# A change to a kernel

A Trainium2 kernel in raw Bass. Each change is traced through the code before it is run; then its result is given, and at the end why.

## The inputs

The reference program's inputs, by name, type and shape:

~~~text
x: float32 [4096, 128]
adj: float32 [4096, 4096]
L0_gnn_W1: float32 [64, 128]
L0_gnn_W2: float32 [64, 64]
L0_gnn_W3: float32 [64, 128]
L0_gnn_U1: float32 [2, 128, 128]
L0_gnn_U2: float32 [2, 128, 128]
L0_gnn_ln_g: float32 [128]
L0_gnn_ln_b: float32 [128]
~~~

## The kernel

This version passes the check below. Parts that the changes do not touch are left out, as marked.

~~~python
import math
from contextlib import ExitStack
import concourse.bass as bass
from concourse import mybir
FP32 = mybir.dt.float32
FP32R = mybir.dt.float32r
BF16 = mybir.dt.bfloat16
INT32 = mybir.dt.int32
ALU = mybir.AluOpType
ACT = mybir.ActivationFunctionType
AX = mybir.AxisListType
def gnn_kernel(
# ... lines 13 to 25 left out
):
    N, D = x.shape
    DA = w1.shape[0]
    STEPS = u1T.shape[1]
    P = 128
    T = N // P
    BI = adjT.shape[3]
    NB = N // BI
    TB = BI // P
    JT = N // P
    UNIT = 1024
    NU = N // UNIT
    UB = TB * NU
    MU = JT // 2
# ... lines 40 to 45 left out
    RING = 4
    JQ = JT // 8
    PARTS = JT // JQ
# ... lines 49 to 70 left out
    with ctx:
# ... lines 72 to 75 left out
        def sem(name):
            return ctx.enter_context(nc.semaphore(name))
# ... lines 78 to 83 left out
        xn = sb("xn", [P, T, D])
# ... lines 85 to 87 left out
        xaT = sb("xaT", [D, N])
        kA = sb("kA", [P, N], FP32R)
        kB = sb("kB", [DA + 2, N], FP32R)
        mq = sb("mq", [P, 2, 2, BI], FP32R)
        qA, qB = mq[:, 0, 0, :], mq[:, 0, 1, :]
        adj_in = sb("adj_in", [P, RING, JQ, BI])
# ... lines 94 to 99 left out
        t1 = sb("t1", [P, TB, D])
        t2 = sb("t2", [P, TB, D])
        wq = sb("wq", [D, P])
        wk = sb("wk", [D, P])
        w1_sb = sb("w1_sb", [DA, D])
        w2T_sb = sb("w2T_sb", [DA, DA])
        u_sb = sb("u_sb", [D, 2, STEPS, D])
        gain = sb("gain", [P, D])
        shift = sb("shift", [P, D])
        ident = sb("ident", [P, P])
        ones = sb("ones", [P, P])
        before = sb("before", [P, P])
# ... lines 112 to 206 left out
        rowexp = adj_in[:].rearrange("p (h r) a b -> p h (r a b)", h=2)
        first_exp = xa[:].rearrange("p t d -> p (t d)")
        natural = adj_in[:].rearrange("p (h r) a b -> p h (r a b)", h=2)
        flowT = z[:].rearrange("p t d -> p (t d)")
        NAT = N // 4
        NAT_LAG = 6
        ZT = TB // 2
        rest_in = ebuf[:, 0:N // UNIT, :].rearrange("p a b -> p (a b)").rearrange("p (k c e) -> p c k e", k=8, c=N // CHUNK)
        spare = xf[:].rearrange("p (a t) d -> p a (t d)", a=N // UNIT)
# ... lines 216 to 221 left out
        rest = ebuf[:, 0:N // UNIT, :].rearrange("p a b -> p (a b)")
        psL = [pb(f"psL{b}", [P, UNIT]) for b in range(3)]
        psO = pb("psO", [P, BI])
        psT = pb("psT", [P, TB, D])
        psQ = psT[:].rearrange("p t d -> p (t d)")
        psS = psQ
# ... lines 228 to 233 stand in the diff
        chain_p = sem("chain_p")
        w_ps, w_sb = sem("w_ps"), sem("w_sb")
        chain_v = sem("chain_v")
        stats_v = sem("stats_v")
# ... lines 238 to 245 stand in the diff
            names += ["listed", "cut_out", "counted"]
            names += ["h_gid", "h_x", "h_ref", "h_xt", "h_xts", "h_q", "h_qhi", "h_qlo",
# ... lines 248 to 250 left out
            if s == 0:
                names += ["h_l", "h_exp", "h_done", "m_l_ps", "m_exp_done"]
                names += ["r_n_ps", "r_n_sb", "m_n_ps", "m_y_sb", "m_yt_ps", "m_yt_sb", "xa_out"]
                names += ["sum_act", "sum_dve", "xf_scaled"]
            else:
# ... lines 256 to 268 stand in the diff
            return 1 if k == units - 1 and units % 3 == 1 else k % 3
        def user_before(k, units):
            before = [b for b in range(-units, k) if buffer(b % units, units) == buffer(k, units)]
            return before[-1]
# ... lines 273 to 283 stand in the diff
            end = flow_window(a)[1]
            fitting = [unit for unit in range(end + 1, NB * UB) if 4 <= unit % UB <= 8]
            return fitting[0] if fitting else None
# ... lines 287 to 292 stand in the diff
                for u in range(MU):
# ... lines 294 to 308 left out
        def features(s):
            return xn if s == 0 else xa
        def flows(s):
# ... lines 312 to 319 stand in the diff
            sp.wait_ge(ready, 1)
            for s in range(STEPS):
                sp.dma_start(list_dram[s].rearrange("(p t) c -> p (t c)", p=P), fresh[:]).then_inc(wiped, 16)
            for s in range(STEPS):
                g = S[s]
                def rank_store(i):
# ... lines 326 to 328 left out
                    with nc.allow_non_contiguous_dma(reason="cuts go out in row order"):
                        sp.dma_start(cut_dram[s][bass.ds(i * BI, BI), :].rearrange("(t p) o -> p (t o)", p=P),
# ... lines 331 to 334 left out
                        for dst, src in ((norm_dram, norm), (top_dram, top_exp)):
                            sp.dma_start(dst[s].rearrange("(p t) o -> p (t o)", p=P)[:, rows],
                                         src[:, rows]).then_inc(over, 16)
                def rank_loads(i, first, ended):
                    for r in range(PARTS):
                        if r == 1 and ended is not None:
                            rank_store(ended)
                        if not (first and r < RING):
                            sp.wait_ge(g["adj_used"], i * PARTS + r - RING + 1)
                        elif s > 0:
                            sp.wait_ge(S[0]["sum_act"], 2 * (T - 1 + r // 2))
                            sp.wait_ge(S[0]["sum_dve"], 2 * (T - 1 + r // 2))
                        sp.dma_start(adj_in[:, r % RING], adjT[i, :, r * JQ:(r + 1) * JQ, :]).then_inc(g["adj_in"][r % RING], 16)
                def flow_load(n):
                    if n >= RING:
                        sp.wait_ge(g["adj_used"], n - RING + 1)
                    sp.dma_start(adj_in[:, n % RING], adjT[n // PARTS, :, bass.ds(n % PARTS * JQ, JQ), :]).then_inc(g["adj_in"][n % RING], 16)
                if s == 0:
# ... lines 353 to 361 left out
                    for dst in (ref_dram, top_dram[1]):
                        sp.dma_start(dst.rearrange("(p t) o -> p (t o)", p=P), ones[:, 0:T]).then_inc(S[1]["cut_late"], 16)
# ... lines 364 to 372 left out
                def mix_loads(i, first):
# ... lines 374 to 376 left out
                    sp.dma_start(cutA[DA:DA + 1, :], rows).then_inc(g["cut_in"], 16)
                    sp.dma_start(cutA[DA + 1:DA + 2, :], rows).then_inc(g["cut_in"], 16)
                    sp.dma_start(cutB[DA + 1:DA + 2, :], rows).then_inc(g["cut_in"], 16)
                if s == 0:
# ... lines 381 to 394 left out
                    sp.wait_ge(g["adj_used"], NB * PARTS)
# ... lines 396 to 403 left out
                else:
# ... lines 405 to 415 left out
                    def result_store(r, i):
                        sp.wait_ge(g["res_sb"], r * NB + i + 1)
                        sp.dma_start(out[i * BI:(i + 1) * BI, :].rearrange("(t p) d -> p t d", p=P),
                                     t1[:]).then_inc(stored, 16)
# ... lines 420 to 430 left out
        def _(pool):
            n = 0
            def link(ins):
                nonlocal n
                n += 1
                ins.then_inc(pool_c, 1)
                pool.wait_ge(pool_c, n)
# ... lines 438 to 455 left out
            link(nc.gpsimd.iota(sign[DA:DA + 2, :], pattern=[[0, 1]], base=1, channel_multiplier=-2,
                                allow_small_or_imprecise_dtypes=True))
            link(nc.gpsimd.memset(power[:], -0.5))
            pool.sem_inc(ready, 1)
# ... lines 460 to 469 stand in the diff
                        last = nc.gpsimd.tensor_tensor(square, square, ident[:], ALU.add)
                        last.then_inc(g["self_in"], 1)
                def add_x(i, h):
                    pool.wait_ge(g["r_zo_sb"], 2 * i + h + 1)
                    pool.sem_inc(met, 1)
                    rows = slice(i * TB + h * ZT, i * TB + (h + 1) * ZT)
                    nc.gpsimd.tensor_tensor(t2[:, 0:ZT, :], t2[:, 0:ZT, :], xn[:, rows, :], ALU.add).then_inc(g["r_zx_sb"], 1)
# ... lines 477 to 515 left out
                else:
                    add_self(0)
                    pool.wait_ge(S[s - 1]["xa_out"], 16 * NB)
# ... lines 519 to 578 left out
                else:
# ... lines 580 to 601 left out
                    def add_rows(r, i):
                        pool.wait_ge(g["centred"], r * NB + i + 1)
                        pool.sem_inc(met, 1)
                        chained(nc.gpsimd.tensor_tensor(t1[:], t1[:], gain[:].unsqueeze(1).to_broadcast([P, TB, D]), ALU.mult))
                        chained(nc.gpsimd.tensor_tensor(t1[:], t1[:], shift[:].unsqueeze(1).to_broadcast([P, TB, D]), ALU.add))
# ... lines 607 to 613 stand in the diff
                    with pool.Fori(0, sweeps) as r:
                        pool.sem_clear(chain_p)
# ... lines 616 to 628 left out
        def _(pe):
            pe.wait_ge(loaded_first, 16 * LOADS_FIRST)
            nc.tensor.matmul(psQ[:, 0:DA], w1_sb[:], w2T_sb[:], start=True, stop=True).then_inc(w_ps, 1)
            pe.wait_ge(w_sb, 1)
            pe.wait_ge(ready, 2)
# ... lines 634 to 648 stand in the diff
                        c = (i * TB + t) * P
                        last = nc.tensor.transpose(psT[:, t, :], flowT[:, c:c + P], ident[:])
                    last.then_inc(g["r_n_ps"], 1)
                def z_terms(i, h):
# ... lines 653 to 655 left out
                    for e in range(ZT):
# ... lines 657 to 660 left out
                        last = nc.tensor.matmul(psT[:, 2 * e + 1, :], xaT[:, c:c + P], u_sb[:, 1, 0, :], start=True, stop=True)
# ... lines 662 to 672 left out
                def rank_q(i):
                    nc.tensor.matmul(psQ, wq[:], xaT[:, cols(i)], start=True, stop=True).then_inc(g["r_q_ps"], 1)
# ... lines 675 to 681 stand in the diff
                                            start=(j == 0), stop=(j == JT - 1))
                    if j % JQ == JQ - 1:
                        last.then_inc(g["adj_used"], 1)
                def rank_block(i, prev, more, turn):
                    def adj_with(k):
# ... lines 687 to 694 stand in the diff
                            pe.wait_ge(g["r_q_lo2"], i + 1)
                        for u in range(NU):
                            k = t * NU + u
                            if k == UB - 2 and more:
                                if prev is not None:
                                    pe.wait_ge(g["st_tally"], prev + 1)
# ... lines 701 to 706 stand in the diff
                                nc.tensor.matmul(o, qA[:, t * P:(t + 1) * P], kA[:, c:c + BI], start=True, stop=False)
                                last = nc.tensor.matmul(o, qB[0:DA + 2, t * P:(t + 1) * P], kB[0:DA + 2, c:c + BI],
                                                        start=False, stop=True)
                            last.then_inc(g["r_l_ps"], 1)
                            if prev is not None:
                                if k == slot(2, UB):
                                    pe.wait_ge(g["r_q_lo2"], i + 1)
                                if s == 0 and i * UB + k in ROWS_AT:
                                    to_rows(ROWS_AT[i * UB + k])
                                if s > 0 and k == slot(3, UB):
                                    z_terms(prev, 0)
                                if s > 0 and k == slot(8, UB):
                                    z_terms(prev, 1)
                                if k == slot(12, UB):
# ... lines 721 to 723 left out
                                    else:
                                        pe.wait_ge(g["r_z_sb"], 2 * prev + 2)
# ... lines 726 to 731 stand in the diff
                                    adj_part(a, j)
                            else:
                                if k == 1:
                                    if prev is not None:
                                        pe.wait_ge(g["r_o_sb"], i)
                                    else:
                                        pe.wait_ge(S[0]["xf_scaled"], NB)
                                for j in adj_with(k):
                                    adj_part(i, j)
                def tile_rows(r, c):
                    pe.wait_ge(g["h_x"], r * (PT * 16) + (c + 1) * 16)
                    nc.tensor.transpose(psT[:, 0, :], xgs[:, tile_slot(c), :], ident[:]).then_inc(g["h_xt"], 1)
                def tile_q(r, c):
                    pe.wait_ge(g["h_xts"], r * PT + c + 1)
                    nc.tensor.matmul(psQ[:, 0:P], wq[:], xgT[:], start=True, stop=True).then_inc(g["h_q"], 1)
                def tile_logits(r, c, n, bank):
                    if n == 0:
                        pe.wait_ge(g["h_qlo"], r * PT + c + 1)
                    for hb in range(2):
                        cc = (n * 2 + hb) * BI
                        o = psL[bank][:, hb * BI:(hb + 1) * BI]
                        nc.tensor.matmul(o, hqA, kA[:, cc:cc + BI], start=True, stop=False)
                        last = nc.tensor.matmul(o, hqB[0:DA + 2, :], kB[0:DA + 2, cc:cc + BI], start=False, stop=True)
                    last.then_inc(g["slot_full"], 1)
                def ranks(i):
# ... lines 757 to 766 stand in the diff
                    for j in range(0, RING * JQ // 2):
                        adj_part(FLOWS, j)
# ... lines 769 to 778 left out
                if s == 0:
                    to_rows(FLOWS - 1)
                    for j in range(RING * JQ // 2, RING * JQ):
                        adj_part(FLOWS, j)
# ... lines 783 to 786 left out
                if s == 0:
                    tiles = pe.value_load(count[0:1, 0:1], min_val=1, max_val=T)
                    def prepare_q(n):
# ... lines 790 to 792 left out
                        nc.tensor.matmul(psQ[:, 0:P], wq[:], oT[:, 0:P], start=True, stop=True).then_inc(g["h_q"], 1)
# ... lines 794 to 804 left out
                    pe.wait_ge(g["r_n_sb"], FLOWS)
# ... lines 806 to 823 left out
                    def mix_q(i):
                        nc.tensor.matmul(psQ, wq[:], xaT[:, cols(i)], start=True, stop=True).then_inc(g["m_q_ps"], 1)
                    def mix_block(i, prev, more):
                        def logits(u):
                            if not (prev is None and user_before(u, MU) < 0):
                                pe.wait_ge(g["m_exp_done"], i * MU + user_before(u, MU) + 1)
                            for hb in range(2):
                                j = 2 * u + hb
                                o = psL[buffer(u, MU)][:, hb * BI:(hb + 1) * BI]
                                nc.tensor.matmul(o, kA[:, j * P:(j + 1) * P], mqA(i), start=True, stop=False)
                                last = nc.tensor.matmul(o, kB[:, j * P:(j + 1) * P], mqB(i, slice(0, DA + 2)),
# ... lines 835 to 837 left out
                        for u in range(MU):
                            logits(u)
                            if u >= LAG:
                                if u == LAG and prev is not None:
                                    pe.wait_ge(g["m_o_sb"], i)
                                weigh(i, u - LAG)
                            elif prev is not None:
                                weigh(prev, MU - LAG + u)
                            if prev is not None:
                                if u == slot(3, MU):
# ... lines 848 to 857 stand in the diff
                            j = 2 * u + hb
                            last = nc.tensor.matmul(psO[:], xs[:, j, :], ekept[:, u % 2, hb * BI:(hb + 1) * BI],
                                                    start=(j == 0), stop=(j == JT - 1))
                        last.then_inc(g["mixed"], 1)
                    LAG = 2
                    mix_q(0)
                    mix_block(0, None, True)
# ... lines 865 to 873 stand in the diff
                    sweeps = pe.value_load(count[0:1, 0:1], min_val=1, max_val=SWEEPS)
# ... lines 875 to 879 left out
                    def mix_q(r, i):
                        nc.tensor.matmul(psQ, wq[:], xaT[:, cols(i)], start=True, stop=True).then_inc(g["m_q_ps"], 1)
                    def mix_logits(r, i, u):
                        w = SLOT["mix", i * MU + u]
                        slot_free(r, w)
                        for hb in range(2):
                            j = 2 * u + hb
                            o = psL[w % 3][:, hb * BI:(hb + 1) * BI]
                            nc.tensor.matmul(o, kA[:, j * P:(j + 1) * P], mqA(i), start=True, stop=False)
                            last = nc.tensor.matmul(o, kB[:, j * P:(j + 1) * P], mqB(i, slice(0, DA + 2)),
# ... lines 890 to 941 left out
                    with pe.Fori(0, sweeps) as r:
                        pe.wait_ge(g["h_qlo"], r * PT + 2)
                        pe.wait_ge(g["h_read"], r * PT + 1)
                        mix_q(r, 0)
# ... lines 946 to 958 left out
        def _(act):
            act.wait_ge(w_ps, 1)
            nc.scalar.copy(wq[:, 0:DA], psQ[:, 0:DA])
            nc.scalar.copy(wq[:, DA:P], psQ[:, 0:DA]).then_inc(w_sb, 1)
# ... lines 963 to 973 stand in the diff
                def rank_o_copy(i):
                    act.wait_ge(g["adj_used"], i * PARTS + PARTS)
                    nc.scalar.copy(flowT[:, i * BI:(i + 1) * BI] if s == 0 else oT[:], psO[:]).then_inc(g["r_o_sb"], 1)
                def rows_copy(i):
                    act.wait_ge(g["r_n_ps"], i + 1)
                    nc.scalar.copy(xf[:, i * TB:(i + 1) * TB, :], psT[:]).then_inc(g["r_n_sb"], 1)
                def other_copy(i, h):
# ... lines 981 to 983 left out
                    nc.scalar.copy(t2[:, 0:ZT, :], z_pair[:, :, 1, :]).then_inc(g["r_zo_sb"], 1)
                def mix_o_copy(i):
                    act.wait_ge(g["mixed"], i * MU + MU)
                    nc.scalar.copy(oT[:], psO[:]).then_inc(g["m_o_sb"], 1)
                def xaT_copy(i):
                    act.wait_ge(g["m_yt_ps"], i + 1)
                    nc.scalar.copy(xaT[:, cols(i)], psQ).then_inc(g["m_yt_sb"], 1)
                def add_rows(i, n):
                    t, q = n // 4, n % 4
                    if q % 2 == 0:
                        act.wait_ge(g["nat_in"][t % 2], i * (TB * 8) + 16 * (t // 2 + 1))
                        piece = natural[:, t % 2, q * NAT:(q + 1) * NAT]
                        nc.scalar.activation(piece, piece, ACT.Copy,
                                             accum_out=rowsum[:, bass.ds(i * TB + t, 1), q]).then_inc(g["sum_act"], 1)
# ... lines 998 to 1005 left out
                def rank_block(i, prev, more, turn):
                    for t in range(TB):
                        for u in range(NU):
                            k = t * NU + u
                            if prev is not None and k == slot(4, UB):
                                stats_prob(prev)
                            act.wait_ge(g["umax"], i * UB + k + 1)
                            ps = psL[(turn + k) % 3]
                            nc.scalar.activation(ps[:], ps[:], ACT.Exp, bias=umax[:, bass.ds(i * UB + k, 1)],
                                                 scale=1.0, accum_out=usum[:, bass.ds(i * UB + k, 1)]).then_inc(g["r_exp_done"], 1)
                            if k == UB - 4 and more:
                                q_hi(g["r_q_ps"], g["r_q_hi"], i + 1, 0, TB - 1)
                            if s > 0 and k == UB - 2:
                                rank_o_copy(i)
                            if s == 0 and i * UB + k in OVER_AT:
                                rank_o_copy(OVER_AT[i * UB + k])
                            if k == UB - 1 and more:
                                q_hi(g["r_q_ps"], g["r_q_hi2"], i + 1, TB - 1, TB)
                            if s == 0 and i * UB + k - 1 in ROWS_AT:
                                rows_copy(ROWS_AT[i * UB + k - 1])
                            if prev is not None:
                                if s > 0 and k in (slot(3, UB), slot(8, UB)):
                                    other_copy(prev, 0 if k == slot(3, UB) else 1)
                                if k == slot(10, UB):
                                    stats_half(prev)
                def tile_rows_copy(r, c):
                    act.wait_ge(g["h_xt"], r * PT + c + 1)
                    nc.scalar.copy(xgT[:], psT[:, 0, :]).then_inc(g["h_xts"], 1)
                def tile_q_hi(r, c):
                    act.wait_ge(g["h_q"], r * PT + c + 1)
                    nc.scalar.copy(hqA, psQ[:, 0:P]).then_inc(g["h_qhi"], 1)
                def tile_exp(r, c, n, bank, ready_at):
                    if n == 0:
                        act.wait_ge(g["h_ref"], r * (PT * 32) + (c + 1) * 32)
                    act.wait_ge(g["slot_full"], ready_at)
                    st = tile_slot(c)
# ... lines 1042 to 1052 stand in the diff
                    for n in range(2):
                        tile_exp(0, 0, n, n % 3, n + 1)
# ... lines 1055 to 1059 left out
                if s == 0:
                    rows_copy(FLOWS - 1)
# ... lines 1062 to 1065 left out
                if s == 0:
                    tiles = act.value_load(count[0:1, 0:1], min_val=1, max_val=T)
                    def prepare_q(n):
                        act.wait_ge(g["h_xt"], n + 1)
                        nc.scalar.copy(oT[:, 0:P], psT[:, 0, :]).then_inc(g["h_xts"], 1)
                        act.wait_ge(g["h_q"], n + 1)
                        nc.scalar.copy(qA[:, 0:P], psQ[:, 0:P]).then_inc(g["h_qhi"], 1)
# ... lines 1073 to 1093 left out
                    def mix_block(i, prev, more):
                        for u in range(MU):
                            act.wait_ge(g["m_l_ps"], i * MU + u + 1)
                            if not (prev is None and u < 2):
                                act.wait_ge(g["masked"], i * MU + u - 1)
                            nc.scalar.activation(eraw[:, u % 2, :], psL[buffer(u, MU)][:], ACT.Exp).then_inc(g["m_exp_done"], 1)
                            if prev is not None and u == 1:
                                mix_o_copy(prev)
                            if prev is not None and u == slot(5, MU):
                                xaT_copy(prev)
                            if u >= NAT_LAG:
                                add_rows(i, u - NAT_LAG)
                            elif prev is not None:
# ... lines 1107 to 1112 stand in the diff
                    mix_q_hi(0)
                    mix_block(0, None, True)
# ... lines 1115 to 1124 stand in the diff
                        st = tile_slot(c)
                        act.wait_ge(g["h_mid"], r * PT + c + 1)
# ... lines 1127 to 1130 left out
                    def mix_exp(r, n):
# ... lines 1132 to 1135 left out
                        nc.scalar.activation(raw_unit(n), psL[w % 3][:], ACT.Exp).then_inc(g["slot_read"], 1)
                    def mix_o_copy(r, i):
                        act.wait_ge(g["mixed"], r * (NB * MU) + (i + 1) * MU)
                        nc.scalar.copy(oT[:], psO[:]).then_inc(g["m_o_sb"], 1)
                    def mix_q_hi(r, i):
                        act.wait_ge(g["m_q_ps"], r * NB + i + 1)
                        nc.scalar.copy(mqA(i), psQ).then_inc(g["m_q_hi"], 1)
                    def centre(r, i, ln):
                        act.wait_ge(g["rstd_sb"], r * (NB * 2) + i * 2 + ln + 1)
                        if ln == 0:
                            act.wait_ge(stored, r * (NB * 16) + i * 16 + 16)
                        for t in range(TB):
                            last = nc.scalar.activation(t1[:, t, :], (yn if ln == 0 else t1)[:, t, :], ACT.Identity,
                                                        bias=offset[:, t:t + 1], scale=rstd[:, t:t + 1])
                        last.then_inc(g["centred"] if ln == 0 else g["res_sb"], 1)
                    def sweep_block(r, i):
                        p, c = i // 2, i // 2 + 2
                        ahead = i % 2 == 0 and p < PAIRS - 2
                        for u in range(MU):
                            mix_exp(r, i * MU + u)
                            if u == 10 and i > 0:
                                centre(r, i - 1, 0)
                            if u == 15 and i > 0:
                                centre(r, i - 1, 1)
# ... lines 1160 to 1177 left out
                    with act.Fori(0, sweeps) as r:
                        mix_q_hi(r, 0)
# ... lines 1180 to 1192 stand in the diff
            sorting = [0]
# ... lines 1194 to 1197 left out
            def link(ins):
                linked[0] += 1
                ins.then_inc(chain_v, 1)
                dve.wait_ge(chain_v, linked[0])
            def arrived(sem_, value):
                dve.wait_ge(sem_, value)
                dve.sem_inc(chain_v, 1)
                linked[0] += 1
# ... lines 1206 to 1212 left out
            v.memset(t1[:], 1.0)
# ... lines 1214 to 1216 left out
            link(v.tensor_copy(kB[DA:DA + 2, :].rearrange("p (b c) -> p b c", c=BI),
                               t1[DA:DA + 2, :, :].rearrange("p t d -> p (t d)").unsqueeze(1).to_broadcast([2, NB, BI])))
            for s in range(STEPS):
                g = S[s]
                top, rel, prob, cum, keep = sorted_views(s)
                restart, TOP = restarts[s], TOPS[s]
                SORTS = 2 * TOP // 8
# ... lines 1224 to 1234 stand in the diff
                    dve.wait_ge(hi, i + 1)
                    c = slice(first * P, last * P)
                    v.tensor_tensor(qB[0:DA, c], psQ[0:DA, c], qA[0:DA, c].bitcast(FP32), ALU.subtract).then_inc(lo, 1)
# ... lines 1238 to 1251 left out
                def rel_step(i, n):
                    if n == 0:
                        return v.tensor_copy(mx[:], top[:, :, 0])
                    if n == 1:
                        return v.tensor_tensor(rel[:], top[:], bc(mx[:], TOP), ALU.subtract)
# ... lines 1257 to 1364 left out
                def tile_q_lo(r, c):
                    dve.wait_ge(g["h_qhi"], r * PT + c + 1)
                    v.tensor_tensor(hqB[0:DA, :], psQ[0:DA, 0:P], hqA[0:DA, :].bitcast(FP32), ALU.subtract).then_inc(g["h_qlo"], 1)
                def sort_over():
                    dve.wait_ge(sorted_v, sorting[0])
                def rank_block(i, prev, more, turn):
# ... lines 1371 to 1375 left out
                    for t in range(TB):
                        for u in range(NU):
# ... lines 1378 to 1385 left out
                            for c in range(CU):
# ... lines 1387 to 1398 left out
                                if prev is not None:
# ... lines 1400 to 1403 left out
                            if s > 0 and prev is not None and k in (slot(5, UB), slot(10, UB)):
                                z_rows(prev, 0 if k == slot(5, UB) else 1)
                            if u == NU - 1:
                                sort_over()
                                if t == 0 and prev is not None:
# ... lines 1409 to 1411 left out
                            if prev is not None and k == UB - 3:
# ... lines 1413 to 1416 left out
                            if k == UB - 3 and more:
# ... lines 1418 to 1430 stand in the diff
                    sort_step(TB - 1, n)
# ... lines 1432 to 1449 left out
                if s == 0:
                    tiles = dve.value_load(count[0:1, 0:1], min_val=1, max_val=T)
                    def prepare(n):
                        dve.wait_ge(g["h_qhi"], n + 1)
                        v.tensor_tensor(qB[0:DA, 0:P], psQ[0:DA, 0:P], qA[0:DA, 0:P].bitcast(FP32), ALU.subtract).then_inc(g["h_qlo"], 1)
# ... lines 1455 to 1591 left out
                    def add_rows(i, n):
                        t, q = n // 4, n % 4
                        if q % 2 == 1:
                            dve.wait_ge(g["nat_in"][t % 2], i * (TB * 8) + 16 * (t // 2 + 1))
                            v.tensor_reduce(rowsum[:, bass.ds(i * TB + t, 1), q], natural[:, t % 2, q * NAT:(q + 1) * NAT],
                                            AX.X, ALU.add).then_inc(g["sum_dve"], 1)
                    def scale_rows(i):
                        tiles_ = bass.ds(i * TB, TB)
                        dve.wait_ge(g["sum_act"], i * (2 * TB) + 2 * TB)
                        arrived(g["sum_dve"], i * (2 * TB) + 2 * TB)
# ... lines 1602 to 1604 left out
                        v.tensor_tensor(xf[:, tiles_, :], xf[:, tiles_, :], bc(rinv[:, tiles_], D), ALU.mult).then_inc(g["xf_scaled"], 1)
                    def mix_block(i, prev, more):
                        fresh_chain()
                        for u in range(MU):
                            dve.wait_ge(g["m_exp_done"], i * MU + u + 1)
                            if not (prev is None and u < 2):
# ... lines 1611 to 1613 left out
                            if prev is not None:
                                if u == slot(4, MU):
                                    attend_y(prev)
                                if u == NAT_LAG + 1:
                                    scale_rows(prev)
                            if u >= NAT_LAG:
                                add_rows(i, u - NAT_LAG)
                            elif prev is not None:
# ... lines 1622 to 1627 stand in the diff
                    mix_block(0, None, True)
# ... lines 1629 to 1637 stand in the diff
                    largest = top_sb[:, 0:NEXT]
                    factor = [math.exp(SPAN / 2 ** k) for k in range(FINE + 1)]
                    def tile_begin(r, c, exps_at):
                        st = tile_slot(c)
                        arrived(g["slot_read"], exps_at)
# ... lines 1643 to 1765 left out
                    def cut_rows(r, i):
# ... lines 1767 to 1770 left out
                        link(v.scalar_tensor_tensor(out=mqB(i, slice(DA, DA + 2)), in0=cuth[DA:DA + 2, :].bitcast(FP32), scalar=sign[DA:DA + 2, :],
                                                    in1=cutB[DA:DA + 2, :], op0=ALU.mult, op1=ALU.add))
# ... lines 1773 to 1780 left out
                    def spread(rows):
                        for t in range(TB):
                            last = v.bn_stats(parts[:, t, :], rows[:, t, :])
                        link(last)
                        for t in range(TB):
                            last = v.bn_aggr(moments[:, t, :], parts[:, t, :])
                        link(last)
                        v.tensor_scalar(nmean[:], moments[:, :, 0], -1.0, None, ALU.mult)
                        v.tensor_scalar(var[:], moments[:, :, 1], LN_EPS, None, ALU.add).then_inc(g["var_sb"], 1)
                    def z_add(r, i):
                        arrived(g["m_z_ps"], r * NB + i + 1)
                        link(v.tensor_tensor(t2[:], psT[:], bc(norm[:, i * TB:(i + 1) * TB], D), ALU.mult))
# ... lines 1793 to 1800 stand in the diff
                        if n == 8:
# ... lines 1802 to 1849 left out
                    link(v.memset(cutB[DA:DA + 1, :], 0.0))
# ... lines 1851 to 1861 left out
                    with dve.Fori(0, sweeps) as r:
# ... lines 1863 to 1865 left out
                        for i in range(NB):
# ... lines 1867 to 1874 stand in the diff
    import numpy as np
# ... lines 1876 to 1878 left out
    arrays = {
        "x": x,
        "xT": x.T,
        "adj": adj,
        "adjT": adj.reshape(n // BI, BI, n // 128, 128).transpose(0, 3, 2, 1),
        "w1": L0_gnn_W1,
        "w2T": L0_gnn_W2.T,
        "w3T": L0_gnn_W3.T,
# ... lines 1887 to 1901 left out
~~~

## The check

Each version is built for the chip and then run in the instruction-level simulator with its race detector on. The run must end, and the outputs must be finite and agree with the reference within bounds. A version can fail by a data race, a semaphore race, a deadlock, NaN or inf, wrong values, a read of memory that it has not written, or a refusal by the build. The simulator fills memory that was never written with NaN and refuses most reads of bytes that still belong to an earlier tile.

## Change 1, to the kernel above

~~~diff
--- before.py
+++ after.py
@@ -228,6 +228,7 @@
         z_pair = psT[:].rearrange("p (e w) d -> p e w d", w=2)
         loaded = sem("loaded")
         loaded_first = sem("loaded_first")
+        xt_in = [sem(f"xt_in{u}") for u in range(NU)]
         ready = sem("ready")
         pool_c = sem("pool_c")
         met = sem("met")
@@ -238,8 +239,11 @@
         sorted_v = sem("sorted_v")
         wiped = sem("wiped")
         stored = sem("stored")
+        adj_arrived = [sem(f"adj_in_{k}") for k in range(RING)]
+        def adj_loads(s, i, r):
+            return ((s * NB + i) * (PARTS // RING) + r // RING + 1) * 16
         def step_sems(s):
-            names = ["k_ps", "k_act", "k_dve"]
+            names = ["k_ps", "k_act", "k_dve", "k_pool"]
             names += ["r_q_ps", "r_q_hi", "r_q_lo", "r_q_hi2", "r_q_lo2", "r_l_ps", "r_exp_done", "r_o_sb"]
             names += ["umax", "adj_used", "self_in"]
             names += ["st_rel", "st_prob", "st_half", "st_ehalf", "st_hard", "st_cut", "st_before", "st_tally", "st_place"]
@@ -256,13 +260,13 @@
                 names += ["slot_full", "slot_read", "h_read", "cut_late"]
                 names += ["r_z_ps", "r_zo_sb", "r_zx_sb", "r_z_sb", "m_z_ps", "m_z_add", "var_sb", "rstd_sb", "centred", "normed", "res_sb"]
             signals = {name: sem(f"{name}{s}") for name in names}
-            signals["adj_in"] = [sem(f"adj_in{s}_{k}") for k in range(RING)]
+            signals["adj_in"] = adj_arrived
             if s == 0:
                 signals["nat_in"] = [sem(f"nat_in_{k}") for k in range(2)]
             return signals
         S = [step_sems(s) for s in range(STEPS)]
         block = ctx.enter_context(nc.Block())
-        LOADS_FIRST, LOADS = 5, 5
+        LOADS_FIRST, LOADS = 4, 5
         def cols(i, w=BI):
             return bass.ds(i * w, w)
         def buffer(k, units):
@@ -273,11 +277,15 @@
         def slot(k, units):
             return k * units // 16
         FLOWS = 6
+        FLOW_FROM = 3
         def flow_window(a):
-            return a * NB * UB // FLOWS, (a + 1) * NB * UB // FLOWS
+            units = NB * UB - FLOW_FROM
+            return FLOW_FROM + a * units // FLOWS, FLOW_FROM + (a + 1) * units // FLOWS
         def flow_parts(unit):
             a = next(b for b in range(FLOWS) if unit < flow_window(b)[1])
             first, end = flow_window(a)
+            if unit < first:
+                return a, range(0)
             before = max(unit - first - 1, 0) * JT // (end - first - 1)
             return a, range(before, max(unit - first, 0) * JT // (end - first - 1))
         def flow_rows(a):
@@ -287,6 +295,8 @@
         ROWS_AT = {flow_rows(a): a for a in range(FLOWS) if flow_rows(a) is not None}
         OVER_AT = {flow_window(a)[1] - 1: a for a in range(FLOWS)}
         assert len(ROWS_AT) == FLOWS - 1 and len(set(unit // UB for unit in ROWS_AT)) == FLOWS - 1
+        def k_bank(u):
+            return (0, 2, 1, 0)[u]
         def sweep_slots():
             order = []
             for i in range(NB):
@@ -312,8 +322,11 @@
             return xn if s == 0 else xf
         @block.sync
         def _(sp):
-            for dst, src in ((w1_sb[:], w1), (w2T_sb[:], w2T), (wk[:, 0:DA], w3T), (wk[:, DA:P], w3T), (xaT[:], xT)):
+            for dst, src in ((w1_sb[:], w1), (w2T_sb[:], w2T), (wk[:, 0:DA], w3T), (wk[:, DA:P], w3T)):
                 sp.dma_start(dst, src).then_inc(loaded_first, 16)
+            for u in range(NU):
+                sp.dma_start(xaT[:, u * UNIT:(u + 1) * UNIT], xT[:, u * UNIT:(u + 1) * UNIT]).then_inc(xt_in[u], 16)
+            sp.wait_ge(xt_in[1], 16)
             for dst, src in ((xn[:], x.rearrange("(t p) d -> p t d", p=P)), (u_sb[:, 0], u1T),
                              (u_sb[:, 1], u2T), (gain[:], ln_g), (shift[:], ln_b)):
                 sp.dma_start(dst, src).then_inc(loaded, 16)
@@ -460,10 +473,14 @@
             for s in range(STEPS):
                 g = S[s]
                 source = x if s == 0 else xa_dram
+                for u in range(NU):
+                    c = slice(u * UNIT, (u + 1) * UNIT)
+                    pool.wait_ge(g["k_act"], u + 1)
+                    nc.gpsimd.tensor_copy(kB[0:DA, c], kA[0:DA, c]).then_inc(g["k_pool"], 1)
                 if s == 0:
                     pool.wait_ge(wiped, 16 * STEPS)
                 def add_self(i):
-                    pool.wait_ge(g["adj_in"][i % RING], (i * (PARTS // RING) + i // RING) * 16 + 16)
+                    pool.wait_ge(g["adj_in"][i % RING], adj_loads(s, i, i))
                     pool.sem_inc(met, 1)
                     for t in range(TB):
                         square = adj_in[:, i % RING, t, t * P:(t + 1) * P]
@@ -607,7 +624,8 @@
                         nc.gpsimd.tensor_tensor(t1[:], t1[:], xn[:, i * TB:(i + 1) * TB, :], ALU.add).then_inc(g["normed"], 1)
                     def scaled(r, i):
                         spread_of(r, i, 0)
-                        add_rows(r, i)
+                        if i < NB - 1:
+                            add_rows(r, i)
                         spread_of(r, i, 1)
                     gather_tile(0, 1)
                     tile_store(0, 0)
@@ -634,15 +652,21 @@
             for s in range(STEPS):
                 g = S[s]
                 xs, fs = features(s), flows(s)
-                if s > 0:
-                    pe.wait_ge(S[s - 1]["m_yt_sb"], NB)
-                for u in range(NU):
-                    if u >= 3:
-                        pe.wait_ge(g["k_dve"], u - 2)
+                def k_unit(of, u):
                     for hb in range(2):
-                        last = nc.tensor.matmul(psL[u % 3][:, hb * BI:(hb + 1) * BI], wk[:],
+                        last = nc.tensor.matmul(psL[k_bank(u)][:, hb * BI:(hb + 1) * BI], wk[:],
                                                 xaT[:, (2 * u + hb) * BI:(2 * u + hb + 1) * BI], start=True, stop=True)
-                    last.then_inc(g["k_ps"], 1)
+                    last.then_inc(of["k_ps"], 1)
+                def first_q(of):
+                    nc.tensor.matmul(psQ, wq[:], xaT[:, cols(0)], start=True, stop=True).then_inc(of["r_q_ps"], 1)
+                if s == 0:
+                    for u in range(NU):
+                        pe.wait_ge(xt_in[u], 16)
+                        if u == NU - 1:
+                            pe.wait_ge(g["k_dve"], 1)
+                        k_unit(g, u)
+                        if u == 0:
+                            first_q(g)
                 def to_rows(i):
                     pe.wait_ge(g["r_o_sb"], i + 1)
                     for t in range(TB):
@@ -675,7 +699,7 @@
                 def adj_part(i, j):
                     r = j // JQ
                     if j % JQ == 0:
-                        pe.wait_ge(g["adj_in"][r % RING], (i * (PARTS // RING) + r // RING) * 16 + 16)
+                        pe.wait_ge(g["adj_in"][r % RING], adj_loads(s, i, r))
                         if r == i:
                             pe.wait_ge(g["self_in"], (i + 1) * TB)
                     last = nc.tensor.matmul(psO[:], fs[:, j, :], adj_in[:, r % RING, j % JQ, :],
@@ -687,8 +711,6 @@
                         counts = (0,) + (2,) * 8 + (3, 3) + (2,) * 5
                         assert len(counts) == UB and sum(counts) == JT
                         return range(sum(counts[:k]), sum(counts[:k + 1]))
-                    if prev is None:
-                        pe.wait_ge(loaded, 16 * LOADS)
                     pe.wait_ge(g["r_q_lo"], i + 1)
                     for t in range(TB):
                         if t == TB - 1:
@@ -701,6 +723,12 @@
                                 rank_q(i + 1)
                             if not (prev is None and k < 3):
                                 pe.wait_ge(g["r_exp_done"], i * UB + k - 2)
+                            if prev is None and k < NU:
+                                if s > 0 and k == 2:
+                                    pe.wait_ge(S[s - 1]["m_yt_sb"], NB)
+                                    k_unit(g, NU - 1)
+                                pe.wait_ge(g["k_dve"], NU - 1 if k < 2 else NU)
+                                pe.wait_ge(g["k_pool"], max(k + 1, NU - 1) if k < 2 else NU)
                             for hb in range(2):
                                 c = (u * 2 + hb) * BI
                                 o = psL[(turn + k) % 3][:, hb * BI:(hb + 1) * BI]
@@ -726,6 +754,8 @@
                                     ranks(prev)
                             if s == 0:
                                 a, flow = flow_parts(i * UB + k)
+                                if i * UB + k == FLOW_FROM:
+                                    pe.wait_ge(loaded, 16 * LOADS)
                                 if a > 0 and i * UB + k == flow_window(a)[0] + 1:
                                     pe.wait_ge(g["r_o_sb"], a)
                                 for j in flow:
@@ -757,10 +787,8 @@
                     pe.wait_ge(g["st_hard"], i + 1)
                     nc.tensor.matmul(psS[:, 0:TB], before[:], hard[:], start=True, stop=True)
                     nc.tensor.matmul(psS[:, TB:2 * TB], ones[:], hard[:], start=True, stop=True).then_inc(g["st_before"], 1)
-                rank_q(0)
-                pe.wait_ge(g["k_dve"], NU)
                 for i in range(NB):
-                    rank_block(i, i - 1 if i > 0 else None, i < NB - 1, i % 3)
+                    rank_block(i, i - 1 if i > 0 else None, i < NB - 1, (i + 1) % 3)
                 pe.wait_ge(g["st_tally"], NB - 1)
                 if s == 0:
                     pe.wait_ge(g["r_o_sb"], FLOWS)
@@ -848,10 +876,13 @@
                                     mix_to_rows(prev)
                                 if u == slot(5, MU):
                                     mix_back(prev)
-                            if u == slot(10, MU) and more:
+                            if u == slot(10, MU):
                                 if prev is not None:
                                     pe.wait_ge(g["m_yt_sb"], prev + 1)
-                                mix_q(i + 1)
+                                if more:
+                                    mix_q(i + 1)
+                                else:
+                                    first_q(S[s + 1])
                     def weigh(i, u):
                         pe.wait_ge(g["masked"], i * MU + u + 1)
                         for hb in range(2):
@@ -865,9 +896,14 @@
                     with pe.Fori(1, NB - 1) as i:
                         mix_block(i, i - 1, True)
                     mix_block(NB - 1, NB - 2, False)
-                    for u in range(MU - LAG, MU):
-                        weigh(NB - 1, u)
-                    pe.wait_ge(g["m_yt_sb"], NB - 1)
+                    k_unit(S[s + 1], 0)
+                    weigh(NB - 1, MU - 2)
+                    pe.wait_ge(g["m_exp_done"], NB * MU)
+                    k_unit(S[s + 1], 1)
+                    k_unit(S[s + 1], 2)
+                    weigh(NB - 1, MU - 1)
+                    assert LAG == 2
+                    pe.wait_ge(S[s + 1]["r_q_lo2"], 1)
                     mix_to_rows(NB - 1)
                     mix_back(NB - 1)
                 else:
@@ -963,11 +999,9 @@
             for s in range(STEPS):
                 g = S[s]
                 top, rel, prob, cum, keep = sorted_views(s)
-                for u in range(NU):
-                    c = slice(u * UNIT, (u + 1) * UNIT)
-                    act.wait_ge(g["k_ps"], u + 1)
-                    nc.scalar.copy(kA[:, c], psL[u % 3][:])
-                    nc.scalar.copy(kB[0:DA, c], psL[u % 3][0:DA, :]).then_inc(g["k_act"], 1)
+                def k_hi(of, u):
+                    act.wait_ge(of["k_ps"], u + 1)
+                    nc.scalar.copy(kA[:, u * UNIT:(u + 1) * UNIT], psL[k_bank(u)][:]).then_inc(of["k_act"], 1)
                 def q_hi(ps, sb_, i, first=0, last=TB):
                     act.wait_ge(ps, i + 1)
                     nc.scalar.copy(qA[:, first * P:last * P], psQ[:, first * P:last * P]).then_inc(sb_, 1)
@@ -1042,11 +1076,16 @@
                     nc.scalar.activation(rowexp[:, st, n * UNIT:(n + 1) * UNIT], psL[bank][:], ACT.Exp,
                                          bias=hrefs[:, st:st + 1], scale=1.0,
                                          accum_out=hsum[:, st, n:n + 1]).then_inc(g["slot_read"], 1)
-                q_hi(g["r_q_ps"], g["r_q_hi"], 0, 0, TB - 1)
-                act.wait_ge(g["r_q_lo"], 1)
-                q_hi(g["r_q_ps"], g["r_q_hi2"], 0, TB - 1, TB)
+                def first_q_hi(of):
+                    q_hi(of["r_q_ps"], of["r_q_hi"], 0, 0, TB - 1)
+                    q_hi(of["r_q_ps"], of["r_q_hi2"], 0, TB - 1, TB)
+                if s == 0:
+                    for u in range(NU):
+                        k_hi(g, u)
+                        if u == 0:
+                            first_q_hi(g)
                 for i in range(NB):
-                    rank_block(i, i - 1 if i > 0 else None, i < NB - 1, i % 3)
+                    rank_block(i, i - 1 if i > 0 else None, i < NB - 1, (i + 1) % 3)
                 if s > 0:
                     tile_rows_copy(0, 0)
                     tile_q_hi(0, 0)
@@ -1107,6 +1146,8 @@
                                 add_rows(prev, u - NAT_LAG + MU)
                             if more and u == slot(11, MU):
                                 mix_q_hi(i + 1)
+                            if not more and u == slot(11, MU):
+                                first_q_hi(S[s + 1])
                     def mix_q_hi(i):
                         act.wait_ge(g["m_q_ps"], i + 1)
                         nc.scalar.copy(mqA(i), psQ).then_inc(g["m_q_hi"], 1)
@@ -1115,10 +1156,14 @@
                     with act.Fori(1, NB - 1) as i:
                         mix_block(i, i - 1, True)
                     mix_block(NB - 1, NB - 2, False)
+                    for u in range(NU - 1):
+                        k_hi(S[s + 1], u)
                     mix_o_copy(NB - 1)
                     xaT_copy(NB - 1)
                     for n in range(MU - NAT_LAG, MU):
                         add_rows(NB - 1, n)
+                        if n == MU - NAT_LAG + 2:
+                            k_hi(S[s + 1], NU - 1)
                 else:
                     sweeps = act.value_load(count[0:1, 0:1], min_val=1, max_val=SWEEPS)
                     def tile_cut(r, c):
@@ -1180,13 +1225,13 @@
                         for i in range(NB):
                             sweep_block(r, i)
                         mix_o_copy(r, NB - 1)
-                        centre(r, NB - 1, 0)
-                        centre(r, NB - 1, 1)
                         tile_rows_copy(r, PT + 1)
                         tile_q_hi(r, PT + 1)
+                        centre(r, NB - 1, 0)
                         for n in range(NU):
                             w = SLOT["tile", PAIRS - 2, n]
                             tile_exp(r, PT + 1, n, w % 3, r * SW + AHEAD + w + 1)
+                        centre(r, NB - 1, 1)
         @block.vector
         def _(dve):
             linked = [0]
@@ -1224,11 +1269,15 @@
                 WIDE = WIDES[s]
                 WU = UNIT // WIDE
                 W8 = NU * WU * 8
-                for u in range(NU):
+                def k_lo(of, u):
                     c = slice(u * UNIT, (u + 1) * UNIT)
-                    dve.wait_ge(g["k_act"], u + 1)
-                    v.tensor_tensor(kA[DA:P, c], psL[u % 3][DA:P, :], kA[DA:P, c].bitcast(FP32),
-                                    ALU.subtract).then_inc(g["k_dve"], 1)
+                    dve.wait_ge(of["k_act"], u + 1)
+                    v.tensor_tensor(kA[DA:P, c], psL[k_bank(u)][DA:P, :], kA[DA:P, c].bitcast(FP32),
+                                    ALU.subtract).then_inc(of["k_dve"], 1)
+                def first_q_lo(of):
+                    link(v.memset(qB[DA:DA + 2, :].bitcast(FP32), 0.0))
+                    q_lo(of["r_q_hi"], of["r_q_lo"], 0, 0, TB - 1)
+                    q_lo(of["r_q_hi2"], of["r_q_lo2"], 0, TB - 1, TB)
                 def bc(ap, n):
                     return ap.unsqueeze(2).to_broadcast([P, TB, n])
                 def q_lo(hi, lo, i, first, last):
@@ -1418,13 +1467,15 @@
                                 q_lo(g["r_q_hi"], g["r_q_lo"], i + 1, 0, TB - 1)
                             if k == 0 and prev is not None:
                                 q_lo(g["r_q_hi2"], g["r_q_lo2"], i, TB - 1, TB)
-                link(v.memset(qB[DA:DA + 2, :].bitcast(FP32), 0.0))
-                if s > 0:
+                if s == 0:
+                    for u in range(NU):
+                        k_lo(g, u)
+                        if u == 0:
+                            first_q_lo(g)
+                else:
                     link(v.memset(hqB[DA:DA + 2, :].bitcast(FP32), 0.0))
-                q_lo(g["r_q_hi"], g["r_q_lo"], 0, 0, TB - 1)
-                q_lo(g["r_q_hi2"], g["r_q_lo2"], 0, TB - 1, TB)
                 for i in range(NB):
-                    rank_block(i, i - 1 if i > 0 else None, i < NB - 1, i % 3)
+                    rank_block(i, i - 1 if i > 0 else None, i < NB - 1, (i + 1) % 3)
                 for n in range(SORTS):
                     if s > 0 and n == SORTS - 4:
                         tile_q_lo(0, 0)
@@ -1622,6 +1673,8 @@
                                 add_rows(prev, u - NAT_LAG + MU)
                             if more and u == slot(12, MU):
                                 mix_q_lo(i + 1)
+                            if not more and u == slot(12, MU):
+                                first_q_lo(S[s + 1])
                     link(v.memset(cutB[DA:DA + 1, :], 0.0))
                     dve.wait_ge(g["norm_in"], 16)
                     mix_q_lo(0)
@@ -1629,9 +1682,13 @@
                     with dve.Fori(1, NB - 1) as i:
                         mix_block(i, i - 1, True)
                     mix_block(NB - 1, NB - 2, False)
+                    k_lo(S[s + 1], 0)
+                    k_lo(S[s + 1], 1)
                     attend_y(NB - 1)
+                    k_lo(S[s + 1], 2)
                     for n in range(MU - NAT_LAG, MU):
                         add_rows(NB - 1, n)
+                    k_lo(S[s + 1], NU - 1)
                     scale_rows(NB - 1)
                 else:
                     weights = (rowexp[:, 0, :], rowexp[:, 1, :])
@@ -1793,8 +1850,13 @@
                         dve.sem_inc(g["m_z_add"], 1)
                         link(v.tensor_tensor(yn[:], t2[:], z[:, i * TB:(i + 1) * TB, :], ALU.add))
                     def normed_spread(r, i):
-                        arrived(g["normed"], r * NB + i + 1)
+                        arrived(g["normed"], r * (NB - 1) + i + 1)
                         spread(t1)
+                    def last_rows(r):
+                        arrived(g["centred"], r * NB + NB)
+                        link(v.tensor_tensor(t1[:], t1[:], gain[:].unsqueeze(1).to_broadcast([P, TB, D]), ALU.mult))
+                        link(v.tensor_tensor(t1[:], t1[:], shift[:].unsqueeze(1).to_broadcast([P, TB, D]), ALU.add))
+                        link(v.tensor_tensor(t1[:], t1[:], xn[:, (NB - 1) * TB:NB * TB, :], ALU.add))
                     def search_step(r, c, n):
                         if n < 2 * FIRST:
                             halve(c, 1 + n // 2, n % 2)
@@ -1867,8 +1929,9 @@
                             sweep_block(r, i)
                         z_add(r, NB - 1)
                         spread(yn)
-                        normed_spread(r, NB - 1)
                         tile_q_lo(r, PT + 1)
+                        last_rows(r)
+                        spread(t1)
                         tile_begin(r, PT + 1, r * SW + AHEAD + SLOT["tile", PAIRS - 2, NU - 1] + 1)
 BI = 512
 def kernel(x, adj, L0_gnn_W1, L0_gnn_W2, L0_gnn_W3, L0_gnn_U1, L0_gnn_U2, L0_gnn_ln_g, L0_gnn_ln_b):
~~~

### Trace

1. The diff in order.
 - Semaphores: new `xt_in[NU]` and `k_pool`; `adj_in` semaphores are shared by both steps, with `adj_loads(s, i, r)` giving the wait value.
 - Windows: `LOADS_FIRST` 4; `FLOW_FROM = 3` shifts the flow windows; `k_bank` = (0, 2, 1, 0).
 - SP: xT arrives in column chunks.
 - Pool: copies kA[0:DA] to kB; skips the last `add_rows`.
 - PE: `k_unit` and `first_q`; step 1's key units move into step 0's tail, the last one into `rank_block` at k == 2; turn is (i+1)%3.
 - ACT: `k_hi`, `first_q_hi`, moved `centre` calls.
 - DVE: `k_lo`, `first_q_lo`, `last_rows`, and `k_lo` calls placed in the tail of step 0.

2. Sizes. `counts` has 16 entries, `len(counts) == UB`, and sums to 32 = JT. So N = 4096, NU = 4, TB = 4, NB = 8, UB = 16, MU = 16, PARTS = 8, RING = 4. `k_bank` has four entries, which agrees.

3. Do the shared adj_in counts hold? Step 0 loads 64 parts (`sp.wait_ge(g["adj_used"], NB * PARTS)`), 16 per ring slot, so 256. `adj_loads(1, 0, 0)` = (8·2+0+1)·16 = 272, the first load of step 1. `adj_loads(0, 7, 7)` = (14+1+1)·16 = 256. They agree.

4. Flow windows: 125 units over 6 gives starts 3, 23, 44, 65, 86, 107, with end 128. Unit 3 yields range(0, 0), unit 22 yields range(30, 32), unit 127 ends at 32. `flow_rows` gives 24, 52, 68, 87, 116, in blocks 1, 3, 4, 5, 7, so the assertion passes. Features xn are read only after `pe.wait_ge(loaded, 16 * LOADS)` at unit 3.

5. Step 0's key units: banks 0, 2, 1, and unit 3 reuses bank 0 after `k_dve` ≥ 1. Rank block 0 has turn 1: k = 0 uses bank 1 (unit 2), k = 1 bank 2 (unit 1), k = 2 bank 0 (units 0 and 3). The waits `k_dve` ≥ 3 for k < 2 and 4 after cover those reads. kB[0:DA] is written by Pool under `k_pool`, and k = 0 waits for 3. These close.

6. In step 0, `first_q_hi` no longer has the wait on `r_q_lo` between its two copies. May ACT's second psQ read meet DVE's first psQ read? DVE waits `r_q_hi` ≥ 1, after which ACT may still be reading columns 384:512 of the same bank. The Trainium skill's page on PSUM says reads of one bank by ScalarE and VectorE collide also. DVE does `k_lo(g, 0)`, 1024 columns, and a memset before it arrives, while ACT needs only 512 columns of copying, so overlap is unlikely, but no semaphore forbids it. For step 1 the same pair is ordered: DVE reaches u = 12 after `m_exp_done` of unit 12, which ACT issues after both copies. This is a possible fault, not one met on every schedule.

7. Step 0's tail, banks. With MU = 16, units 12 to 15 use banks 0, 1, 2, 1. `logits(15)` waits for unit 13's exp, so bank 0 is free for `k_unit(S[s + 1], 0)`. `pe.wait_ge(g["m_exp_done"], NB * MU)` frees the other two. xaT columns of blocks 0 to 5 are new, because the wait at slot(10) demands `m_yt_sb` ≥ 7. `pe.wait_ge(S[s + 1]["r_q_lo2"], 1)` protects psQ before `mix_to_rows`. This closes.

8. Step 0's tail, order per engine.
 - ACT: `k_hi` 0, 1, 2; `mix_o_copy(7)`; `xaT_copy(7)`; `add_rows` 10, 11, 12; `k_hi(S[1], 3)`; `add_rows` 13 to 15.
 - DVE: `k_lo` 0, 1; `attend_y(7)`; `k_lo` 2; `add_rows`; `k_lo(S[1], 3)`; `scale_rows(7)`.
 - PE: `k_unit` 0, 1, 2; `mix_to_rows(7)`; `mix_back(7)`; then step 1's `rank_block(0, None, True, 1)`.
 Everything up to `k_hi(S[1], 2)` and `xaT_copy(7)` can proceed, since those increments come from earlier instructions.

9. Who produces the fourth `k_ps` of step 1? Only `k_unit(g, NU - 1)` under `if s > 0 and k == 2`, in PE's k loop. So PE must get past k = 0 and k = 1. At k = 0, `r_q_lo`, `k_dve` ≥ 3 and `k_pool` ≥ 3 need only units 0 to 2, and `adj_with(0)` is empty. The k = 0 logits go through.

10. At k = 1 the logits go out, then the s > 0 branch runs before k advances: `if k == 1:`, prev is None, so `pe.wait_ge(S[0]["xf_scaled"], NB)`. Is the eighth increment available by then? `scale_rows(prev)` in the mix blocks runs for prev 0 to 6, which gives 7. The eighth is `scale_rows(NB - 1)`, and the diff puts `k_lo(S[s + 1], NU - 1)` directly before it on the same queue.

11. That `k_lo` begins with `dve.wait_ge(of["k_act"], u + 1)`, value 4. `k_act` 4 comes from ACT's `k_hi(S[s + 1], NU - 1)`, which begins with `act.wait_ge(of["k_ps"], u + 1)`, value 4. `k_ps` stands at 3 until PE reaches k = 2, and PE stands at k = 1 waiting for `xf_scaled` 8, which stands at 7. PE waits for DVE, DVE for ACT, ACT for PE: a cycle. The Trainium skill's page on the architecture says each engine has its own instruction stream and meets the others only through semaphores, and nothing later in DVE's stream can move ahead of a wait. ACT is further stuck before `add_rows` 13 to 15, whose sums `scale_rows(7)` also needs.

12. Before the change the wait at k = 1 was harmless: all key units of step 1 were computed before `rank_block`, and `scale_rows(7)` preceded every step 1 wait on DVE. The change moved unit 3 after the wait and its consumer ahead of the increment.

13. The remaining places. `normed` counts NB − 1 per sweep and DVE waits `r * (NB - 1) + i + 1`, which agrees. At the end of a sweep, ACT does `tile_q_hi` then `centre` 0, DVE does `tile_q_lo` then `last_rows` on `centred`, and the four tile exps come before `centre` 1, so no cycle shows there. t1 is written by DVE only after `centred`, and `var` is rewritten after the same wait.

14. Forecast: the cycle through `xf_scaled`, `k_act` and `k_ps` is met on every schedule at the start of step 1. The unordered psQ reads of step 6 come earlier but depend on timing and on how reads against reads are judged. The run is expected to stop with PE, ACT and DVE waiting on each other.

Verdict before the run: it deadlocks (chance of passing: 3 in 100).

### Result

The version failed with a data race.

~~~text
PsumBankConflict: PSUM bank conflict (core 0): DVE READ(psT) and the earlier Activation READ(psT) both use PSUM bank 7, partitions 0-31, and nothing orders them: the earlier instruction is Activation instruction #5 and engine DVE is only synchronized with Activation instructions through #4.
Prior Instruction I-6189 : ACT TensorCopy wait:S[r_q_ps0]>=1 out=[dt.float32r@mq_set+384:[[2048, 128], [1, 128]]] in=[dt.float32@psT_set+384:[[512, 128], [1, 128]]]  update:S[r_q_hi20]++1
Current Instruction I-8631 : DVE TensorTensor wait:S[r_q_hi0]>=1 out=[dt.float32r@mq_set+512:[[2048, 64], [1, 384]]] in=[dt.float32@psT_set:[[512, 64], [1, 384]], dt.float32@mq_set:[[2048, 64], [1, 384]]] op=AluOpType.subtract  update:S[r_q_lo0]++1
~~~

## Trying a fix

Step 6 found the race: the Activation read of columns 384:512 (`I-6189`) and the DVE read of 0:384 (`I-8631`) share bank 7, and `r_q_hi0` covers only the first copy. DVE must await `r_q_hi2`. Steps 9 to 11 add a cycle, shared by Pool's `self_in`; unit 3 must precede k == 1's waits.

~~~diff
--- before.py
+++ after.py
@@ -725,5 +725,5 @@
                                 pe.wait_ge(g["r_exp_done"], i * UB + k - 2)
                             if prev is None and k < NU:
-                                if s > 0 and k == 2:
+                                if s > 0 and k == 1:
                                     pe.wait_ge(S[s - 1]["m_yt_sb"], NB)
                                     k_unit(g, NU - 1)
@@ -1277,4 +1277,5 @@
                 def first_q_lo(of):
                     link(v.memset(qB[DA:DA + 2, :].bitcast(FP32), 0.0))
+                    dve.wait_ge(of["r_q_hi2"], 1)
                     q_lo(of["r_q_hi"], of["r_q_lo"], 0, 0, TB - 1)
                     q_lo(of["r_q_hi2"], of["r_q_lo2"], 0, TB - 1, TB)
~~~

DVE now reads psQ only after both ACT copies; in step 1 ACT makes them at u = 11, before DVE's u = 12, so no cycle arises. Unit 3 is issued before PE waits for `xf_scaled` or `self_in`, so ACT, DVE and Pool can pass their fourth key unit. Bank 0 is free, because k = 0 waited for `k_dve` ≥ 3. The risk is another hidden fault in left-out tail or sweep lines. Chance of passing: 68 in 100.

The patched version passed the check.

The run confirms that no reported fault remains; the patched version was not run on a chip. The patch cures both faults, though neither hunk was tested alone. "DVE must await `r_q_hi2`" is too strong: in step 0 an ACT wait for `r_q_lo` before its second copy would also order the reads, and step 1's pair was ordered already. Likewise, that unit 3 must precede the waits at k == 1 holds only while at least one of ACT, DVE and Pool keeps its wait for the fourth key unit ahead of `add_rows` 14, `scale_rows(7)` or `add_self(0)` respectively. Given up: unit 3's place at k == 2. The overlap of DVE's first subtraction with ACT's second copy was the race itself.

## Why change 1 failed

The check, like the Trainium skill's PSUM page, treats two engines' reads of one bank × quadrant as a conflict even at disjoint columns. The deleted `act.wait_ge(g["r_q_lo"], 1)` had held ACT's second copy until DVE's first subtraction finished.

The page measured ScalarE-read with VectorE-read collisions, with wrong data. Whether these two overlap on a chip was not run; DVE does `k_lo(g, 0)` first.

For the second fault, read from the code, the rule is that a producer must not stand behind a wait whose increment comes only after that producer's own consumers.

The trace in hindsight. Step 6 found the exact pair but judged it "a possible fault, not one met on every schedule", weighing durations. The check objects to reads that nothing orders, whatever their timing, so the report was certain and came at step 0's start. Step 14 therefore ranked the faults wrongly.

The cycle of steps 9 to 11 holds from the printed lines, but that second fault was never run on its own: the race ended the first run, and the patched version removes both. Step 10 missed another wait at the same unit. `adj_part(0, 0)` waits for `self_in`, and Pool reaches `add_self(0)` of step 1 only after its four waits on `k_act`. Moving DVE's last `k_lo` behind `scale_rows(NB - 1)` would therefore not have been enough.

Step 11 is loose on one point. Of ACT's `add_rows` 13 to 15, the printed lines give only 14 work there, as `q % 2 == 0` requires.

To carry over. When a change drops a wait between two engines' accesses to one PSUM bank and 32-partition quadrant, ask which wait still orders each pair, reads against reads and disjoint columns included, and do not discount an unordered pair by estimated durations.
